# A change to a kernel

A Trainium2 kernel in raw Bass. Each change is traced through the code before it is run; then its result is given, and at the end why.

## The inputs

From the reference program:

~~~python
kernel_name = 'mk_gnn_ffn_d1_gnn_r8_b8a4d5'
~~~

The reference program's inputs, by name, type and shape:

~~~text
x: float32 [1250, 768]
src: int32 [41250]
dst: int32 [41250]
L0_gnn_W1: float32 [768, 768]
L0_gnn_att_src1: float32 [768]
L0_gnn_att_dst1: float32 [768]
L0_gnn_b1: float32 [768]
L0_gnn_W2: float32 [768, 768]
L0_gnn_att_src2: float32 [768]
L0_gnn_att_dst2: float32 [768]
L0_gnn_b2: float32 [768]
L0_ffn_Wqkv: float32 [768, 2304]
L0_ffn_Wproj: float32 [768, 768]
L0_ffn_Wrouter: float32 [768, 8]
L0_ffn_W1: float32 [8, 768, 384]
L0_ffn_W2: float32 [8, 384, 768]
L0_ffn_ln1_g: float32 [768]
L0_ffn_ln1_b: float32 [768]
L0_ffn_ln2_g: float32 [768]
L0_ffn_ln2_b: float32 [768]
~~~

## The kernel

This version passes the check below. Parts that the changes do not touch are left out, as marked.

~~~python
import math
import numpy as np
import concourse.bass as bass
from concourse import mybir
from contextlib import ExitStack
N = 1250
P = 125
T = N // P
D = 768
KD = D // 128
HALF = D // 2
EDGES = 41250
H = 12
HD = D // H
NE = 8
FF = 384
# ... lines 17 to 21 left out
GQ = 250
# ... lines 23 to 26 left out
BANK = 512
S = 128
TILES = (2 * N + NE * (S - 1)) // S
ROW = D + NE
# ... lines 31 to 104 left out
        self.eng, self.sem, self.base, self.turn, self.n = eng, sem, 0, 0, 0
    def did(self, ins):
        ins.then_inc(self.sem, 1)
        self.n += 1
    def wait(self):
        self.eng.wait_ge(self.sem, self.turn + (self.base + self.n))
    def loop(self, i, per):
        self.base, self.n, self.turn, self.per = self.base + self.n, 0, i * per, per
    def end(self, turns):
        assert self.n == self.per, (self.n, self.per)
        self.base, self.n, self.turn = self.base + turns * self.per, 0, 0
def build(nc, x, src, dst, gw1, gas1, gad1, gb1, gw2, gas2, gad2, gb2,
# ... lines 117 to 130 left out
    def put(name, shape, dt, at=None):
        n = int(np.prod(shape[1:])) * size[dt]
        n = (n + 31) // 32 * 32
        if at is None:
            at = top[0]
            top[0] += n
        put.end = at + n
        assert base + put.end <= nc.sbuf_usable_end, (name, put.end)
        return nc.alloc_sbuf_tensor_at(name, shape, dt, offset=base + at)
    ident = put("ident", [128, 128], f32)
# ... lines 141 to 148 left out
    MROW = top[0]
# ... lines 150 to 152 left out
    mrow = put("mrow", [T, P], f32r, at=MROW)
    assert put.end <= top[0]
    mcol = put("mcol", [P, 2, T], f32)
# ... lines 156 to 226 left out
    digit = put("digit", [128, 3, NCOLS], f32, at=put.end)
# ... lines 228 to 237 stand in the diff
    XT = FREE
    xthi = put("xthi", [128, KD, N], f32r, at=XT)
    xtlo = put("xtlo", [128, KD, N], f32r, at=put.end)
    VAT = put.end
    val = put("val", [P, H // 2, T, 128], f32, at=VAT)
# ... lines 243 to 245 left out
    q2 = put("q2", [128, 2, N], f32r, at=put.end)
# ... lines 247 to 251 left out
    wqst = put("wqst", [128, 2, KD, 128], f32, at=put.end)
# ... lines 253 to 262 stand in the diff
    oxlo = put("oxlo", [128, 2, D - 18], f32r, at=put.end)
# ... lines 264 to 266 left out
    wrst = put("wrst", [128, KD, NE], f32, at=put.end)
# ... lines 268 to 273 stand in the diff
    ythi = put("ythi", [128, KD, P], f32r, at=put.end)
    ytlo = put("ytlo", [128, KD, P], f32r, at=put.end)
    RINGS_END = put.end
    xg = put("xg", [S, 2, ROW], f32, at=RINGS)
# ... lines 278 to 310 left out
    index = put("index", [S, 2, TILES], i32, at=put.end)
    later = put("later", [S, 2, TILES], f32, at=put.end)
# ... lines 313 to 320 stand in the diff
    eslot = put("eslot", [S, TILES], i32, at=put.end)
    reach = put("reach", [S, TILES, NE + 1], f32, at=put.end)
    w1hi = put("w1hi", [128, 2, KD, FF], f32r, at=XT)
    w1lo = put("w1lo", [128, 2, KD, FF], f32r, at=put.end)
# ... lines 325 to 339 left out
    with ctx:
        ps = ctx.enter_context(nc.psum_tensor("ps", [128, 8 * BANK], f32))
        sems = {}
        def sem(name):
            if name not in sems:
                sems[name] = ctx.enter_context(nc.semaphore(name))
            return sems[name]
        def bank(b, rows=128, cols=BANK):
            return ps[0:rows, b * BANK:b * BANK + cols]
# ... lines 349 to 367 left out
        def alone(eng):
            eng.sem_inc(sem("passed"), 1)
# ... lines 370 to 379 left out
        def load_split_sp(sp, n, dram, stage, chunks):
            for k in chunks:
                if k >= 2:
                    sp.wait_ge(sem("w_lo"), KD * n + k - 1)
                sp.dma_start(stage[:, k % 2, :], dram[k * 128:(k + 1) * 128, :]).then_inc(sem(f"w_in{k % 2}"), 16)
        def split_act(act, n, stage, hi, chunks=range(KD)):
            for k in chunks:
                act.wait_ge(sem(f"w_in{k % 2}"), 16 * (KD // 2 * n + k // 2 + 1))
                act.activation(hi[:, k, :], stage[:, k % 2, :], ACT.Copy).then_inc(sem("w_hi"), 1)
        def split_pool(pool, n, stage, hi, lo, chunks=range(KD)):
            for k in chunks:
                pool.wait_ge(sem("w_hi"), KD * n + k + 1)
# ... lines 392 to 408 left out
            last.then_inc(sem("tile_raw"), 1)
# ... lines 410 to 415 left out
                pe.wait_ge(sem("tile_yfree"), T + t + 1)
# ... lines 417 to 422 left out
            last.then_inc(sem("tile_y"), 1)
# ... lines 424 to 439 left out
            act.wait_ge(sem("tile_raw"), T + t + 3)
            act.wait_ge(sem("tile_y"), T + t + 1)
            act.activation(halves(txhi2[:, t % 2, :]), two(0, 128, 3 * P), ACT.Relu).then_inc(sem("tile_hi"), 1)
        def result2(act, t):
            act.wait_ge(sem("tile_y"), T + t + 3)
# ... lines 445 to 491 left out
                .then_inc(sem("tile_yfree"), 1)
# ... lines 493 to 518 left out
            dve.wait_ge(sem("w_hi"), KD + k + 1)
# ... lines 520 to 565 left out
        def v_turn(pe, t):
# ... lines 567 to 574 left out
            last.then_inc(sem("tile_raw"), 1)
        def v_half(pe, t, h):
            u = t % 2
            if t == h == 0:
                pe.wait_ge(sem("w_lo"), 3 * KD)
            if h == 0:
                pe.wait_ge(sem("tile_lo"), 2 * T + t + 3)
                if t < 2:
                    pe.wait_ge(sem("agg_read"), 2 * T + t + 1)
                else:
# ... lines 585 to 591 stand in the diff
            act.wait_ge(sem("tile_raw"), 2 * T + t + 3)
            act.activation(xthi[:, :, t * P:(t + 1) * P].rearrange("p (a k) c -> p a k c", a=2),
                           two(t % 2 * 2, 128, 3 * P).rearrange("p a (k c) -> p a k c", k=3), ACT.Copy).then_inc(sem("tile_hi"), 1)
        def v_out(act, t):
            act.wait_ge(sem("tile_y"), 2 * T + t + 3)
            act.activation(val[:, :, t, :].rearrange("p (a r) c -> p a r c", a=2),
                           two(4 + 2 * (t % 2), P, HALF).rearrange("p a (r c) -> p a r c", c=128), ACT.Copy)\
                .then_inc(sem("tile_yfree"), 1)
        def v_lower(dve, t):
            dve.wait_ge(sem("tile_hi"), 2 * T + t + 1)
            dve.tensor_tensor(xtlo[:, :, t * P:(t + 1) * P].rearrange("p (a k) c -> p a k c", a=2),
                              two(t % 2 * 2, 128, 3 * P).rearrange("p a (k c) -> p a k c", k=3),
                              xthi[:, :, t * P:(t + 1) * P].rearrange("p (a k) c -> p a k c", a=2).bitcast(f32),
                              ALU.subtract).then_inc(sem("tile_lo"), 1)
# ... lines 606 to 624 left out
        def source_row1(act, n):
# ... lines 626 to 628 left out
            act.activation(srow[0:k, 0:rows], ps[0:k, SPARE:SPARE + rows], ACT.Copy).then_inc(sem("agg_esb"), 1)
# ... lines 630 to 639 left out
        def product_score1(dve, k):
            if k == 0:
                dve.wait_ge(sem("att_in"), 32)
            dve.wait_ge(sem("w_hi"), k + 1)
# ... lines 644 to 683 left out
            pe.wait_ge(sem("tile_yfree"), T * (n + 1) + 1)
            sums(0, 0, range(T - 1))
            pe.wait_ge(sem("tile_yfree"), T * (n + 1) + 2)
# ... lines 687 to 734 left out
        def leaky(dve, n, t):
            dve.wait_ge(sem("agg_raw"), t + (T * n + 1))
            if n == 0 and t == 1:
                dve.wait_ge(sem("tile_y"), T + 2)
# ... lines 739 to 759 left out
        def agg_dve(dve, order, n, before, finish, after):
            def maximum(t):
                far_max(dve, order, n, t)
                shift_sum(dve, order, n, t)
                shift(dve, order, n, t)
            def step(k):
# ... lines 766 to 783 left out
            maximum(2)
            for k in range(T + 3):
                step(k)
            dve.wait_ge(sem("agg_w"), T * (n + 1))
# ... lines 788 to 793 stand in the diff
        NUM_AT = ((8, 13, 18, 22), (9, 13, 18, 22))
# ... lines 795 to 800 stand in the diff
        def by_pool(j):
# ... lines 802 to 808 left out
        def attention_pe(pe):
            pe.sem_inc(sem("pv"), PV0)
            def project(p, between=None, ahead=None):
                pe.wait_ge(sem("wq_lo"), p + 2)
                if not isinstance(p, int):
                    pe.wait_ge(sem("m_set"), 3 * p)
                for m in range(2):
                    for c, (at, n) in enumerate(CHUNKS):
                        if m:
# ... lines 818 to 826 left out
            def rough(p, e, t):
                if t == 0:
                    pe.wait_ge(sem("q_lo"), 2 * p + e + 1)
# ... lines 830 to 858 stand in the diff
                    o = ps[0:P, (3 + b) * BANK + z * GQ:(3 + b) * BANK + (z + 1) * GQ]
                    pe.matmul(o, kst[:, e, kt * P:(kt + 1) * P], qst[:, e, g * GQ:(g + 1) * GQ],
                              start=True, stop=False)
                    last = pe.matmul(o, k2[:, e, kt * P:(kt + 1) * P], q2[:, e, g * GQ:(g + 1) * GQ],
                                     start=False, stop=True)
                last.then_inc(sem("st"), 1)
            def weighted(p, e, j):
# ... lines 866 to 868 left out
                if kp == 0:
                    pe.wait_ge(sem("o_row"), 2 * NG * p + (NG * e + g + 1))
                    if not (isinstance(p, int) and p == H // 2 - 1 and NG * e + g >= NG + 2):
# ... lines 872 to 887 stand in the diff
                for j in range(LAG):
                    scores(p, e, j)
# ... lines 890 to 897 stand in the diff
                    scores(p, e, j)
                    aside(j - 0.5)
                    weighted(p, e, j - LAG)
                    aside(j)
# ... lines 902 to 904 left out
            def pair(p, last):
                head(p, 0, (p, 1))
                if not last:
                    tail(p, 0, (UNITS - 3, UNITS - 2))
                    project(p + 1, lambda: tail(p, 0, (UNITS - 1,)), lambda: start(p, 1))
                    head(p, 1, (p + 1, 0))
                    start(p + 1, 0, lambda j: weighted(p, 1, UNITS - LAG + j))
                else:
                    start(p, 1, lambda j: weighted(p, 0, UNITS - LAG + j))
                    head(p, 1, None)
                    tail(p, 1)
            for i in range(T - 2):
                v_turn(pe, i + 1)
                v_half(pe, i // 2, i % 2)
            v_turn(pe, T - 1)
            v_half(pe, T // 2 - 1, 0)
            pe.wait_ge(sem("tile_lo"), 3 * T + 2)
            project(0)
# ... lines 923 to 934 stand in the diff
        def attention_act(act):
            def split_qk(p):
                act.wait_ge(sem("wq_in"), 32 * p + 32)
                if not isinstance(p, int) or p > 0:
                    act.wait_ge(sem("qk_raw"), 6 * p)
                act.activation(wqhi[:, :, :, :].rearrange("p m k c -> p (m k c)"),
                               wqst[:, :, :, :].rearrange("p m k c -> p (m k c)"), ACT.Copy).then_inc(sem("wq_hi"), 1)
            def set_raw(p, chunks=range(6)):
                if (not isinstance(p, int) or p > 0) and chunks[0] == 0:
                    act.wait_ge(sem("qk_split"), 2 * p)
                for j in chunks:
# ... lines 946 to 948 left out
                    act.activation(raw[:, m, at:at + n], bank(c, 128, n), ACT.Copy).then_inc(sem("raw_set"), 1)
            def set_k(p, e):
                r = 64 * e
                act.wait_ge(sem("raw_set"), 6 * p + 6)
                act.wait_ge(sem("q_hi"), 2 * p + e + 1)
                act.activation(kst[64 - r:128 - r, e, :], raw[r:r + 64, 1, :], ACT.Copy).then_inc(sem("kst_set"), 1)
            def set_q(p, e):
                r = 64 * e
                act.activation(q2[r:r + 64, e, :], qst[r:r + 64, e, :].bitcast(f32), ACT.Copy).then_inc(sem("q2_set"), 1)
            def set_m(p, e, i):
                r = 64 * (1 - e)
                act.wait_ge(sem("m_raw"), 3 * p + (2 * e + i + 1))
                if i == 0:
# ... lines 962 to 971 stand in the diff
                    act.wait_ge(sem("v_set"), 2 * p + 2)
                b = (6 + (NG * e + g) % 2) * BANK
                act.activation(outt[64 * e:64 * e + HD, ds(p, 1), g * GQ:(g + 1) * GQ].rearrange("c o q -> c (o q)"),
                               ps[0:HD, b:b + GQ], ACT.Copy).then_inc(sem("o_part"), 1)
            def exps(p, e, between):
                for j in range(UNITS):
# ... lines 978 to 980 left out
                    act.activation(prhi[:, n % RING, :], bank(3 + n % 3, P, 2 * GQ), ACT.Exp, scale=float(HD) ** -0.5)
                    wait_lo(act, p, e, j - place(e, j)[1])
                    act.activation(prob[:, n % 3, :], bank(3 + n % 3, P, 2 * GQ), ACT.Exp, scale=float(HD) ** -0.5)\
                        .then_inc(sem("exp"), 1)
# ... lines 985 to 994 stand in the diff
                else:
                    for k in range(KD):
                        (steps, more)[k // 3][5 * (k % 3) + 9] = lambda k=k: split_act(act, 3, wpst, wphi, (k,))
                for g, j in enumerate(NUM_AT[0]):
                    steps[j] = lambda g=g: numerators(p, 0, g)
                if not isinstance(p, int) or p > 0:
                    steps[4] = lambda: numerators(p - 1, 1, NG - 1)
                exps(p, 0, steps)
                if not last:
                    for g, j in enumerate(NUM_AT[1]):
                        more[j] = lambda g=g: numerators(p, 1, g)
                    set_raw(p + 1, (0,))
                    numerators(p, 0, NG - 1)
                    set_raw(p + 1, range(1, 5))
                else:
                    more[4] = lambda: numerators(p, 0, NG - 1)
                    for t in range(2):
                        more[O_HI_AT[t]] = lambda t=t: o_hi(act, t)
                exps(p, 1, more)
            act.sem_inc(sem("exp"), 3)
            act.sem_inc(sem("o_part"), 2)
            for t in range(T // 2 - 1):
# ... lines 1017 to 1019 left out
                v_out(act, t)
                if t == 2:
                    split_qk(0)
            set_raw(0)
# ... lines 1024 to 1034 stand in the diff
            pair(H // 2 - 1, True)
        def lower_part(eng, p, e, j, done):
# ... lines 1037 to 1047 left out
        def attention_dve(dve, order):
            dve.sem_inc(sem("o_row"), 2)
            dve.sem_inc(sem("pr_lo"), 3)
            dve.wait_ge(sem("set_pool"), HEADS_CLEAR)
            def split(p, e, step):
                r = 64 * e
                if step == 0:
                    dve.wait_ge(sem("raw_set"), 6 * p + 3)
                    if not isinstance(p, int) or p > 0:
                        dve.wait_ge(sem("st"), PAIR * p + (UNITS * e - UNITS))
                    dve.tensor_copy(qst[r:r + 64, e, :], raw[r:r + 64, 0, :]).then_inc(sem("q_hi"), 1)
                elif step == 1:
                    dve.wait_ge(sem("raw_set"), 6 * p + 6)
                    dve.tensor_copy(kst[r:r + 64, e, :], raw[r:r + 64, 1, :]).then_inc(sem("k_hi"), 1)
                elif step == 2:
                    dve.wait_ge(sem("q_hi"), 2 * p + e + 1)
                    dve.tensor_tensor(qst[64 - r:128 - r, e, :], raw[r:r + 64, 0, :], qst[r:r + 64, e, :].bitcast(f32),
                                      ALU.subtract).then_inc(sem("q_lo"), 1)
                else:
                    dve.wait_ge(sem("k_hi"), 2 * p + e + 1)
                    dve.tensor_tensor(k2[r:r + 64, e, :], raw[r:r + 64, 1, :], kst[r:r + 64, e, :].bitcast(f32),
                                      ALU.subtract).then_inc(sem("qk_split"), 1)
            def maximum(p, e, t):
                dve.wait_ge(sem("rough"), 20 * p + (10 * e + t + 1))
                dve.tensor_reduce(mcol[:, e, t:t + 1], ps[0:P, 0:N], AX.X, ALU.max, negate=True).then_inc(sem("max"), 1)
            def pv_done(p, e, g):
                dve.wait_ge(sem("pv"), PAIR * p + (UNITS * e + 5 * g + 5 + PV0))
                if e == g == 0:
                    dve.wait_ge(sem("v_set"), 2 * p + 2)
# ... lines 1077 to 1079 left out
            def outputs(p, e, g):
                b = pv_done(p, e, g)
                dve.tensor_copy(zt[64 * e:64 * e + HD, g * GQ:(g + 1) * GQ], ps[HD:2 * HD, b:b + GQ]).then_inc(sem("o_row"), 1)
            def last_outputs(p, g):
# ... lines 1084 to 1088 left out
                dve.tensor_tensor(heads(p, 1, g), ps[0:HD, b:b + GQ], z, ALU.mult).then_inc(sem("o_row"), 1)
# ... lines 1090 to 1093 left out
            def quotients(p, g, both):
                order.wait()
                dve.wait_ge(sem("o_part"), 2 * NG * p + (g + 3))
                dve.tensor_tensor(heads(p, 0, g), heads(p, 0, g), zt[0:HD, g * GQ:(g + 1) * GQ], ALU.mult)
                if both:
                    last = dve.tensor_tensor(heads(p - 1, 1, g), heads(p - 1, 1, g), zt[HD:2 * HD, g * GQ:(g + 1) * GQ], ALU.mult)
                if isinstance(p, int) and p == H // 2 - 1 and g >= len(LAST_AT):
                    last.then_inc(sem("late_rows"), 1)
# ... lines 1102 to 1109 stand in the diff
                        ending(OUT_AT[e].index(j))
                    if j in steps:
                        steps[j]()
            def turn(p, both):
                steps = {LOWER_QK_AT[m]: lambda m=m: lower_qk(dve, p + 1, m) for m in range(2)}
                steps[LOWER_K2_AT] = lambda: split(p, 1, 3)
                head(p, 0, (p, 1), steps, lambda g: outputs(p, 0, g))
                for g in range(NG):
                    if g == 2:
                        outputs(p, 0, NG - 1)
                    inverse(p, g, both)
                    quotients(p, g, both)
                split(p + 1, 0, 0)
                split(p + 1, 0, 2)
                head(p, 1, (p + 1, 0), {SPLIT_AT: lambda: split(p + 1, 0, 1), SPLIT_AT + 1: lambda: split(p + 1, 0, 3)},
                     lambda g: outputs(p, 1, g))
                for step in (0, 2, 1):
                    split(p + 1, 1, step)
                outputs(p, 1, NG - 1)
            def last_turn(p):
                head(p, 0, (p, 1), {LOWER_K2_AT: lambda: split(p, 1, 3)}, lambda g: outputs(p, 0, g))
                outputs(p, 0, NG - 1)
                steps = {j: lambda g=g: inverse(p, g, True) for g, j in enumerate(LAST_AT)}
                steps.update({j + 2: lambda g=g: quotients(p, g, True) for g, j in enumerate(LAST_AT)})
                steps.update({j: lambda t=t: o_lo(dve, t) for t, j in enumerate(O_LO_AT)})
                head(p, 1, None, steps, lambda g: last_outputs(p, g))
                last_outputs(p, NG - 1)
                for g in range(len(LAST_AT), NG):
                    inverse(p, g, True)
                    quotients(p, g, True)
# ... lines 1140 to 1148 stand in the diff
                turn(i + 1, True)
            order.end(H // 2 - 2)
            last_turn(H // 2 - 1)
        def o_hi(act, t):
            if t >= 2:
                act.wait_ge(sem("o_y"), t - 1)
            act.wait_ge(sem("o_row"), NG * (H - 1) + (t // 2 + 3))
# ... lines 1156 to 1165 left out
        def o_pe(pe):
            def product(t):
                u = t % 2
                if t == 0:
                    pe.wait_ge(sem("exp"), PAIR * H // 2 + 3)
                if t == 1:
                    pe.wait_ge(sem("o_row"), NG * H + 2)
                pe.wait_ge(sem("o_lo"), t + 1)
                if t >= 2:
                    pe.wait_ge(sem("o_read"), t - 1)
# ... lines 1176 to 1183 left out
            def turn(t):
                if t == T - 1:
                    pe.wait_ge(sem("n2_row"), T)
                else:
                    pe.wait_ge(sem("n2_row"), t + 1)
                if t >= 1:
                    pe.wait_ge(sem("rows_lo"), t)
                for k in range(KD):
                    if t == T - 1 and k == KD // 2:
                        last.then_inc(sem("tile_raw"), 1)
                        pe.wait_ge(sem("n2_row"), T + 1)
                    at = k // 3 * BANK + k % 3 * P
                    last = pe.transpose(ps[:, at:at + P], xnr[:, t % 2, k * 128:(k + 1) * 128], ident[0:P, 0:P])
                last.then_inc(sem("rows_raw"), 1)
# ... lines 1198 to 1218 left out
            pe.wait_ge(sem("o_read"), T - 1)
# ... lines 1220 to 1238 left out
        def experts_pe(pe):
            def turn(j):
                pe.wait_ge(sem(f"g_in{j % 4}"), 16 * (j // 4 + 1))
                pe.wait_ge(sem("rows_lo"), T + j)
                for k in range(KD):
                    at = k // 3 * BANK + k % 3 * S
                    last = pe.transpose(ps[:, at:at + S], rows(j)[:, k * 128:(k + 1) * 128], ident[:, :])
                last.then_inc(sem("rows_raw"), 1)
# ... lines 1247 to 1293 left out
        def _(sp):
# ... lines 1295 to 1324 left out
            def weights2(k):
                if k < 2:
                    sp.wait_ge(sem("tile_y"), T + 2)
# ... lines 1328 to 1330 left out
                sp.dma_start(wst[:, k % 2, :], gw2[k * 128:(k + 1) * 128, :]).then_inc(sem(f"w_in{k % 2}"), 16)
# ... lines 1332 to 1335 left out
            def row_in(t):
# ... lines 1337 to 1341 left out
                else:
                    sp.wait_ge(sem("tile_raw"), T + t + 1)
# ... lines 1344 to 1365 left out
            sp.wait_ge(sem("tile_y"), 2 * T + 2)
# ... lines 1367 to 1377 left out
            def v_in(t):
                if t >= 3:
                    sp.wait_ge(sem("tile_raw"), 2 * T + t)
# ... lines 1381 to 1383 left out
            def load_qk(p):
                sp.wait_ge(sem("wq_lo"), p + 1)
                for m in range(2):
                    sp.dma_start(wqst[:, m, :, :], wqkv.rearrange("(k r) c -> r k c", r=128)[:, :, ds(m * D + p * 128, 128)])\
                        .then_inc(sem("wq_in"), 16)
# ... lines 1389 to 1395 stand in the diff
            for t in range(T - 2):
# ... lines 1397 to 1408 left out
            def m_row(p, e):
                r = 64 * (1 - e)
                tiles = TURNED_M[1 - e][0]
                sp.wait_ge(sem("m_set"), 3 * p + (2 * e + 1))
                sp.dma_start(q2[r:r + 1, e, 0:tiles * P].bitcast(f32).rearrange("o (t c) -> o t c", t=tiles),
                             mrow[0:tiles, :].bitcast(f32)).then_inc(sem("m_in"), 16)
# ... lines 1415 to 1425 left out
            sp.wait_ge(sem("qk_raw"), 6 * (H // 2))
# ... lines 1427 to 1433 left out
            sp.dma_start(row2[:, 0, :], bcast(ln2g)).then_inc(sem("lnrow_in"), 16)
            sp.wait_ge(sem("w_lo"), 4 * KD)
# ... lines 1436 to 1451 stand in the diff
            sp.dma_start(xg_d.rearrange("(t p) c -> p t c", p=P)[:, :, D:ROW], gate[:, :, :]).then_inc(sem("gates_out"), 16)
# ... lines 1453 to 1464 left out
        def _(pool):
# ... lines 1466 to 1470 left out
            pool.sem_inc(sem("set_pool"), 1)
# ... lines 1472 to 1477 left out
            pool.sem_inc(sem("set_pool"), 1)
            order.did(pool.iota(iota[:, :], [[1, COUNTS_IN_ROW]], base=0, channel_multiplier=0, allow_small_or_imprecise_dtypes=True))
            order.wait()
            pool.sem_inc(sem("set_pool"), 1)
# ... lines 1482 to 1490 left out
            pool.sem_inc(sem("set_pool"), 1)
# ... lines 1492 to 1500 left out
            pool.sem_inc(sem("set_pool"), 1)
            pool.sem_inc(sem("wq_lo"), 1)
            def set_v(p, e, part):
                values = val[:, ds(p, 1), :, HD * e:HD * (e + 1)].rearrange("p o t c -> p (o t) c")
# ... lines 1505 to 1515 stand in the diff
                    if by_pool(j):
                        lower_part(pool, p, e, j, "pr_lo_pool")
                    if j in steps:
                        steps[j]()
            pool.sem_inc(sem("pr_lo_pool"), 3)
            pool.wait_ge(sem("agg_sum"), 2 * T + 2)
            order.did(pool.memset(q2[:, :, :].bitcast(f32), 0.0))
# ... lines 1523 to 1525 left out
            order.did(pool.memset(k2[64:65, 0, :].bitcast(f32), 1.0))
# ... lines 1527 to 1541 stand in the diff
            head(H // 2 - 1, 0, steps)
            head(H // 2 - 1, 1, more)
# ... lines 1544 to 1563 left out
            pool.sem_inc(sem("route_consts"), 1)
            for t in range(T):
                u = t % 2
                pool.wait_ge(sem("o_read"), t + 1)
# ... lines 1568 to 1591 left out
            pool.sem_inc(sem("marked"), 1)
# ... lines 1593 to 1607 left out
        def _(pe):
            pe.sem_inc(sem("tile_raw"), 2)
            pe.sem_inc(sem("tile_y"), 2)
# ... lines 1611 to 1626 left out
                last.then_inc(sem("tile_raw"), 1)
# ... lines 1628 to 1632 left out
                            pe.wait_ge(sem("w_hi"), k + 1)
# ... lines 1634 to 1642 left out
                    last.then_inc(sem("tile_y"), 1)
# ... lines 1644 to 1647 left out
                    pe.wait_ge(sem("tile_yfree"), t + 1)
# ... lines 1649 to 1654 left out
                    last.then_inc(sem("tile_y"), 1)
# ... lines 1656 to 1672 left out
            def tile_all(j):
                pe.wait_ge(sem("cnt_read"), j + 1)
                for h in range(DIGITS):
# ... lines 1676 to 1678 left out
                    def turn(r, first, last):
                        for u in range(8):
                            pe.wait_ge(sem("ohg_ready"), r * 8 + (ALL_STEPS * c + u + 1))
                            pe.matmul(bank(3, P, PACK), ohdg[:, u % 4, :], ohsg[:, u % 4, :],
                                      start=first and u == 0, stop=last and u == 7).then_inc(sem("ohg_free"), 1)
# ... lines 1684 to 1709 left out
                                    pe.wait_ge(sem("tile_yfree"), T + 1 + (i > 0))
# ... lines 1711 to 1733 left out
        def _(act):
# ... lines 1735 to 1753 left out
                act.wait_ge(sem("tile_raw"), t + 1)
# ... lines 1755 to 1759 left out
                act.wait_ge(sem("tile_raw"), t + 3)
                if t in SOURCES_AT:
                    source_row1(act, SOURCES_AT.index(t))
                act.wait_ge(sem("tile_y"), t + 1)
                act.activation(halves(txhi[:, t % 2, :]), two(0, 128, 3 * P), ACT.Copy).then_inc(sem("tile_hi"), 1)
            def result1(t):
                act.wait_ge(sem("tile_y"), t + 3)
# ... lines 1767 to 1781 left out
                act.activation(whi2[:, k, :], wst[:, k % 2, :], ACT.Copy).then_inc(sem("w_hi"), 1)
# ... lines 1783 to 1790 left out
                act.activation(whi[:, k, :], wall[:, k, :], ACT.Copy).then_inc(sem("w_hi"), 1)
# ... lines 1792 to 1874 left out
            def ahead(k):
                if k == 2:
# ... lines 1877 to 1883 stand in the diff
                    v_higher(act, 1)
# ... lines 1885 to 1888 left out
            def last_hi():
                act.wait_ge(sem("logit_raw"), T - 1)
                act.wait_ge(sem("tile_raw"), 3 * T + 3)
# ... lines 1892 to 1906 left out
            act.activation(wrhl[:, :, 0:NE], wrst[:, :, :], ACT.Copy).then_inc(sem("route_act"), 1)
# ... lines 1908 to 1916 left out
            def split_w1(j):
# ... lines 1918 to 1920 left out
                act.activation(w1hi[:, j % 2, :, :].rearrange("p k c -> p (k c)"),
                               w1all[:, ds(e, 1), :, :].rearrange("p o k c -> p (o k c)"), ACT.Copy).then_inc(sem("w1_hi"), 1)
# ... lines 1923 to 1937 left out
            def gelu(j):
# ... lines 1939 to 1941 left out
                act.activation(gel[:, :], bank(2, S, FF), ACT.Gelu).then_inc(sem("gelu"), 1)
            def ht_hi(j):
# ... lines 1944 to 1946 left out
                act.activation(hthi[:, :, :].rearrange("p f c -> p (f c)"), bank(3, 128, KF * S), ACT.Copy).then_inc(sem("ht_hi"), 1)
# ... lines 1948 to 1955 left out
            act.wait_ge(sem("w1_in"), 16 * NE)
# ... lines 1957 to 1982 left out
        def _(dve):
            order = Order(dve, sem("dve_order"))
            dve.sem_inc(sem("tile_lo"), 2)
            dve.sem_inc(sem("tile_yfree"), 2)
# ... lines 1987 to 2018 left out
                dve.wait_ge(sem("w_hi"), k + 1)
# ... lines 2020 to 2037 left out
                    .then_inc(sem("tile_yfree"), 1)
# ... lines 2039 to 2047 left out
                dve.wait_ge(sem("w_hi"), KD + k + 1)
# ... lines 2049 to 2069 left out
            def tile_all(j):
                for h in range(DIGITS):
                    c = DIGITS * j + h
                    nodes = iota[:, :].rearrange("p (c four) -> p c four", four=DIGITS)[:, :, h]
                    def turn(r, first):
                        for u in range(8):
                            dve.wait_ge(sem("ohg_free"), r * 8 + (ALL_STEPS * c + u + 5))
                            if first and u == 0:
                                s_col = d_col = selfc[:, j:j + 1]
                            else:
                                q = r * 8 + (u - 1)
                                s_col, d_col = edge[:, 0, ds(q, 1)], edge[:, 1, ds(q, 1)]
                            dve.tensor_scalar(ohdg[:, u % 4, :], iota[:, j * P:(j + 1) * P], d_col, None, ALU.is_equal)
                            dve.tensor_scalar(ohsg[:, u % 4, :], nodes, s_col, None, ALU.is_equal).then_inc(sem("ohg_ready"), 1)
# ... lines 2084 to 2203 left out
            dve.tensor_scalar(flag[0:1, 0:1], ps[0:1, 2 * BANK:2 * BANK + 1], 0.0, None, ALU.is_gt).then_inc(sem("start_dve"), 1)
# ... lines 2205 to 2216 left out
            with dve.Else():
                order.n = at_branch
                dve.memset(ps[0:P, 2 * BANK:4 * BANK], 0.0).then_inc(sem("cleared"), 1)
# ... lines 2220 to 2244 left out
            def finish2(t, u):
# ... lines 2246 to 2248 left out
                dve.sem_inc(sem("agg_read"), 1)
                dve.sem_inc(sem("x1_row"), 1)
# ... lines 2251 to 2261 left out
                    dve.wait_ge(sem(f"xres_in{u}"), 32 * ((k - 2) // 2 + 1))
                    order.did(dve.tensor_tensor(xres[:, u, :], xres[:, u, :], brow[:, :], ALU.add))
# ... lines 2264 to 2270 stand in the diff
                if k in (T, T + 1):
# ... lines 2272 to 2283 left out
            def residual(t):
# ... lines 2285 to 2292 left out
                dve.sem_inc(sem("o_read"), 1)
                moments(row, u, 0, "c")
            def last_residual():
# ... lines 2296 to 2305 left out
                dve.sem_inc(sem("o_read"), 1)
# ... lines 2307 to 2316 left out
            def last_lo():
                dve.wait_ge(sem("tile_hi"), 3 * T + 1)
                dve.tensor_tensor(ytlo[:, 0:3, :], bank(0, 128, 3 * P).rearrange("p (k c) -> p k c", k=3),
                                  ythi[:, 0:3, :].bitcast(f32), ALU.subtract).then_inc(sem("tile_lo"), 1)
                dve.wait_ge(sem("rows_hi"), T)
                dve.tensor_tensor(ytlo[:, 3:KD, :], bank(1, 128, 3 * P).rearrange("p (k c) -> p k c", k=3),
                                  ythi[:, 3:KD, :].bitcast(f32), ALU.subtract).then_inc(sem("rows_lo"), 1)
            def top(t):
# ... lines 2325 to 2329 left out
                dve.sem_inc(sem("logit_read"), 1)
# ... lines 2331 to 2390 left out
            tiles, cum, first, limit = (ecol[:, c, :] for c in range(4))
# ... lines 2392 to 2531 left out
~~~

## The check

Each version is built for the chip and then run in the instruction-level simulator with its race detector on. The run must end, and the outputs must be finite and agree with the reference within bounds. A version can fail by a data race, a semaphore race, a deadlock, NaN or inf, wrong values, a read of memory that it has not written, or a refusal by the build. The simulator fills memory that was never written with NaN and refuses most reads of bytes that still belong to an earlier tile.

## Change 1, to the kernel above

~~~diff
--- before.py
+++ after.py
@@ -228,10 +228,10 @@
     xres = put("xres", [P, 2, D], f32, at=W2AT)
     xab = put("xab", [P, D], f32, at=put.end)
     xnb = put("xnb", [P, D], f32, at=put.end)
-    wvhi = put("wvhi", [128, KD, D], f32r, at=put.end)
     WVAT = put.end
-    wvst = put("wvst", [128, KD, D], f32, at=WVAT)
-    wvlo = put("wvlo", [128, KD, D], f32r, at=WVAT)
+    wv = put("wv", [128, 2, 2, KD, HALF], f32r, at=WVAT)
+    wvs = put("wvs", [128, 2, 2, KD, HALF], f32, at=WVAT)
+    VTIN = put.end
     vtin = put("vtin", [P, 3, D], f32, at=put.end)
     lnrow = put("lnrow", [P, 2, D], f32, at=ATT)
     GRAPH_TOP = top[0]
@@ -253,10 +253,13 @@
     prob = put("prob", [P, 3, 2 * GQ], f32, at=put.end)
     prhi = put("prhi", [P, RING, 2 * GQ], f32r, at=put.end)
     prlo = put("prlo", [P, RING, 2 * GQ], f32r, at=put.end)
-    vhi = put("vhi", [P, 2, T, 128], f32r, at=put.end)
-    vlo = put("vlo", [P, 2, T, HD], f32r, at=put.end)
+    vhi1 = put("vhi1", [P, T, 128], f32r, at=put.end)
+    vlo1 = put("vlo1", [P, T, HD], f32r, at=put.end)
     zt = put("zt", [128, N], f32, at=put.end)
-    ATT_END = put.end
+    assert put.end <= VTIN
+    vhi0 = put("vhi0", [P, T, 128], f32r, at=VTIN)
+    vlo0 = put("vlo0", [P, T, HD], f32r, at=put.end)
+    vhi, vlo = (vhi0, vhi1), (vlo0, vlo1)
     wphi = put("wphi", [128, KD, D], f32r, at=XT)
     wplo = put("wplo", [128, KD, D], f32r, at=put.end)
     oxhi = put("oxhi", [128, 2, D - 18], f32r, at=put.end)
@@ -268,6 +271,7 @@
     wrhl = put("wrhl", [128, KD, 2 * NE], f32r, at=put.end)
     assert put.end <= VAT
     w1all = put("w1all", [128, NE, KD, FF], f32, at=HEADS)
+    xain1 = put("xain1", [P, D], f32, at=put.end - 4 * KD * FF)
     RINGS = put.end
     accr = put("accr", [P, 2, D], f32, at=RINGS)
     xnr = put("xnr", [P, 2, D], f32, at=put.end)
@@ -313,8 +317,7 @@
     twice = put("twice", [P, T], f32, at=put.end)
     marked = put("marked", [P, 2, T], f32, at=put.end)
     mark16 = put("mark16", [P, 2 * T], f16, at=put.end)
-    xain1 = put("xain1", [P, D], f32, at=max(ATT_END, put.end))
-    xg3 = put("xg3", [S, ROW], f32, at=put.end - 4 * D)
+    xg3 = put("xg3", [S, ROW], f32, at=put.end)
     gslot = put("gslot", [S, TILES], f32, at=put.end)
     gjunk = put("gjunk", [S, 2, NE], f32, at=put.end)
     upto = put("upto", [S, NE], i32, at=put.end)
@@ -585,7 +588,7 @@
                     pe.wait_ge(sem("tile_yfree"), 2 * T + t + 1)
             for k in range(KD):
                 last = three(pe, bank(4 + 2 * u + h, P, HALF), xthi[:, k, t * P:(t + 1) * P], xtlo[:, k, t * P:(t + 1) * P],
-                             wvhi[:, k, h * HALF:(h + 1) * HALF], wvlo[:, k, h * HALF:(h + 1) * HALF], k == 0, k == KD - 1)
+                             wv[:, h, 0, k, :], wv[:, h, 1, k, :], k == 0, k == KD - 1)
             if h == 1:
                 last.then_inc(sem("tile_y"), 1)
         def v_higher(act, t):
@@ -788,6 +791,7 @@
         PV0 = UNITS + RING
         PAIR = 2 * UNITS
         ROUGH_AT = ((3, 5, 7, 9, 11, 13, 15, 17, 19, 21), (6, 8, 9.5, 11, 12.5, 14, 15.5, 17, 20, 21.5))
+        FIRST_ROUGH_AT, FIRST_MAXIMA_AT = (2.5,) + ROUGH_AT[0][1:], 4
         OUT_AT = ((9, 13, 19, 23), (8, 14, 19, 23))
         MAXIMA_AT = ((23,), (18.5, 23))
         TURNED_M = ((T,), (8, T))
@@ -795,6 +799,12 @@
         O_HI_AT, O_LO_AT = (18, 21), (20, 24)
         LAST_AT = (1, 5, 10)
         SPLIT_AT, SET_K_AT, SET_Q_AT, SPLIT_QK_AT, LOWER_QK_AT, LOWER_K2_AT = 2, (0, 3), 7, 9, (12, 14), 17
+        def first(p, e):
+            return isinstance(p, int) and p == 0 and e == 0
+        def maxima_bank(p, e, i):
+            return (3, 7)[i] if first(p, e) else 0
+        def rough_at(p, e):
+            return FIRST_ROUGH_AT if first(p, e) else ROUGH_AT[e]
         def place(e, j):
             n = UNITS * e + j
             return n % 3, 2 if n < 2 else 3
@@ -830,29 +840,31 @@
                     pe.wait_ge(sem("k_hi"), 2 * p + e + 1)
                     pe.wait_ge(sem("kst_set"), 2 * p + e + 1)
                     pe.wait_ge(sem("raw_set"), 6 * p + 6)
-                    if e == 1:
+                    if e == 1 and not first(p, 0):
                         pe.wait_ge(sem("m_set"), 3 * p + 2)
                 else:
                     pe.wait_ge(sem("max"), 20 * p + 10 * e + t)
-                    if e == 0 and t == TURNED_M[1][0]:
+                    if e == 0 and t == TURNED_M[1][0] and not first(p, e):
                         pe.wait_ge(sem("m_set"), 3 * p + 1)
                 for c, (a, b) in enumerate(((0, 512), (512, 1024), (1024, N))):
                     last = pe.matmul(bank(c, P, b - a), qst[:, e, t * P:(t + 1) * P],
                                      kst[:, e, a:b], start=True, stop=True)
                 last.then_inc(sem("rough"), 1)
             def maxima(p, e, i):
-                tiles = TURNED_M[1 - e][i]
+                tiles, b = TURNED_M[1 - e][i], maxima_bank(p, e, i) * BANK
                 pe.wait_ge(sem("max"), 20 * p + 10 * e + tiles)
                 if i == 0:
-                    last = pe.transpose(ps[0:tiles, 0:P], mcol[:, e, 0:tiles], ident[0:P, 0:P])
+                    last = pe.transpose(ps[0:tiles, b:b + P], mcol[:, e, 0:tiles], ident[0:P, 0:P])
                 else:
                     for t in range(TURNED_M[1 - e][0], T):
-                        at = (t - TURNED_M[1 - e][0]) * P
+                        at = b + (t - TURNED_M[1 - e][0]) * P
                         last = pe.transpose(ps[0:1, at:at + P], mcol[:, e, t:t + 1], ident[0:P, 0:P])
                 last.then_inc(sem("m_raw"), 1)
             def scores(p, e, j):
                 g, kp = j // 5, j % 5
                 b, ago = place(e, j)
+                if first(p, e) and j * GQ == 5 * TURNED_M[1][0] * P:
+                    pe.wait_ge(sem("m_set"), 2)
                 pe.wait_ge(sem("exp"), PAIR * p + (UNITS * e + j - ago + 1 + 3))
                 for z in range(2):
                     kt = 2 * kp + z
@@ -872,16 +884,18 @@
                         pe.wait_ge(sem("o_part"), 2 * NG * p + (NG * e + g + 1))
                 if j == 0:
                     pe.wait_ge(sem("v_set"), 2 * p + e + 1)
+                if j == 5 and first(p, e):
+                    pe.wait_ge(sem("m_set"), 2)
                 b = (6 + (NG * e + g) % 2) * BANK
                 for z in range(2):
                     kt = 2 * kp + z
                     hi, lo = prhi[:, r, z * GQ:(z + 1) * GQ], prlo[:, r, z * GQ:(z + 1) * GQ]
-                    pe.matmul(ps[:, b:b + GQ], vhi[:, e, kt, :], hi, start=kt == 0, stop=False)
-                    pe.matmul(ps[0:HD, b:b + GQ], vlo[:, e, kt, :], hi, start=False, stop=False)
-                    last = pe.matmul(ps[:, b:b + GQ], vhi[:, e, kt, :], lo, start=False, stop=kt == T - 1)
+                    pe.matmul(ps[:, b:b + GQ], vhi[e][:, kt, :], hi, start=kt == 0, stop=False)
+                    pe.matmul(ps[0:HD, b:b + GQ], vlo[e][:, kt, :], hi, start=False, stop=False)
+                    last = pe.matmul(ps[:, b:b + GQ], vhi[e][:, kt, :], lo, start=False, stop=kt == T - 1)
                 last.then_inc(sem("pv"), 1)
             def start(p, e, between=lambda j: None):
-                pe.wait_ge(sem("m_set"), 3 * p + (e + 2))
+                pe.wait_ge(sem("m_set"), 1 if first(p, e) else 3 * p + (e + 2))
                 pe.wait_ge(sem("m_in"), 32 * p + (16 * e + 16))
                 pe.wait_ge(sem("qk_split"), 2 * p + (e + 1))
                 pe.wait_ge(sem("q2_set"), 2 * p + (e + 1))
@@ -890,8 +904,10 @@
                     between(j)
             def head(p, e, other):
                 def aside(at):
-                    if other is not None and at in ROUGH_AT[e]:
-                        rough(*other, ROUGH_AT[e].index(at))
+                    if other is not None and at in rough_at(p, e):
+                        rough(*other, rough_at(p, e).index(at))
+                    if first(p, e) and at == FIRST_MAXIMA_AT:
+                        maxima(0, 0, 1)
                     if other is not None and at in MAXIMA_AT[e]:
                         maxima(*other, MAXIMA_AT[e].index(at))
                 for j in range(LAG, UNITS):
@@ -923,12 +939,12 @@
             v_half(pe, T // 2 - 1, 1)
             for t in range(T):
                 rough(0, 0, t)
+                if t == T - 1:
+                    pe.wait_ge(sem("tile_yfree"), 3 * T + 1)
+                    start(0, 0)
+                v_half(pe, (T + t) // 2, t % 2)
                 if t == TURNED_M[1][0] - 1:
                     maxima(0, 0, 0)
-                v_half(pe, (T + t) // 2, t % 2)
-            maxima(0, 0, 1)
-            pe.wait_ge(sem("tile_yfree"), 3 * T + 2)
-            start(0, 0)
             with pe.Fori(0, H // 2 - 1) as p:
                 pair(p, False)
             pair(H // 2 - 1, True)
@@ -962,10 +978,10 @@
                     if e == 1 or not isinstance(p, int) or p > 0:
                         act.wait_ge(sem("m_in"), 32 * p + 16 * e)
                     tiles = TURNED_M[1 - e][0]
-                    act.activation(mrow[0:tiles, :], bank(0, tiles, P), ACT.Copy).then_inc(sem("m_set"), 1)
+                    act.activation(mrow[0:tiles, :], bank(maxima_bank(p, e, i), tiles, P), ACT.Copy).then_inc(sem("m_set"), 1)
                 else:
                     at = P * TURNED_M[1 - e][0]
-                    act.activation(q2[r:r + 1, e, at:N], bank(0, 1, N - at), ACT.Copy).then_inc(sem("m_set"), 1)
+                    act.activation(q2[r:r + 1, e, at:N], bank(maxima_bank(p, e, i), 1, N - at), ACT.Copy).then_inc(sem("m_set"), 1)
             def numerators(p, e, g):
                 act.wait_ge(sem("pv"), PAIR * p + (UNITS * e + 5 * g + 5 + PV0))
                 if e == g == 0:
@@ -985,10 +1001,15 @@
                     if j in between:
                         between[j]()
             def pair(p, last):
-                steps = {SET_K_AT[0]: lambda: set_k(p, 1), SET_Q_AT: lambda: set_q(p, 1), MAXIMA_AT[0][0]: lambda: set_m(p, 1, 0)}
+                steps = {SET_Q_AT: lambda: set_q(p, 1), MAXIMA_AT[0][0]: lambda: set_m(p, 1, 0)}
                 more = {}
+                if first(p, 0):
+                    steps[1] = lambda: v_out(act, T - 1)
+                    steps[math.ceil(FIRST_MAXIMA_AT) + 1] = lambda: set_m(0, 0, 1)
+                else:
+                    steps[SET_K_AT[0]] = lambda: set_k(p, 1)
                 if not last:
-                    steps[SPLIT_QK_AT] = lambda: split_qk(p + 1)
+                    steps[6 if first(p, 0) else SPLIT_QK_AT] = lambda: split_qk(p + 1)
                     more = {LAG - 1: lambda: set_raw(p + 1, (5,)), SET_K_AT[1]: lambda: set_k(p + 1, 0),
                             SET_Q_AT: lambda: set_q(p + 1, 0), math.ceil(MAXIMA_AT[1][0]): lambda: set_m(p + 1, 0, 0),
                             MAXIMA_AT[1][1]: lambda: set_m(p + 1, 0, 1)}
@@ -1024,11 +1045,11 @@
             set_k(0, 0)
             v_out(act, T // 2 - 1)
             set_q(0, 0)
-            for t in range(T // 2, T):
-                if t == T - 1:
+            for t in range(T // 2, T - 1):
+                if t == T - 2:
                     set_m(0, 0, 0)
                 v_out(act, t)
-            set_m(0, 0, 1)
+            set_k(0, 1)
             pair(0, False)
             with act.Fori(0, H // 2 - 2) as i:
                 pair(i + 1, False)
@@ -1102,8 +1123,8 @@
             def head(p, e, other, steps, ending):
                 for j in range(UNITS):
                     for at in (j - 0.5, j):
-                        if other is not None and at in ROUGH_AT[e]:
-                            maximum(*other, ROUGH_AT[e].index(at))
+                        if other is not None and at in rough_at(p, e):
+                            maximum(*other, rough_at(p, e).index(at))
                     if not by_pool(j):
                         lower_part(dve, p, e, j, "pr_lo")
                     if j in OUT_AT[e]:
@@ -1140,9 +1161,10 @@
             for step in range(4):
                 split(0, 0, step)
             for t in range(T):
+                if t == T - 1:
+                    for step in (0, 2, 1):
+                        split(0, 1, step)
                 maximum(0, 0, t)
-            for step in (0, 2, 1):
-                split(0, 1, step)
             turn(0, False)
             with dve.Fori(0, H // 2 - 2) as i:
                 order.loop(i, NG)
@@ -1389,7 +1411,7 @@
             x_in(0)
             x_in(1)
             for k in range(KD):
-                sp.dma_start(wvst[:, k, :], wqkv[k * 128:(k + 1) * 128, 2 * D:3 * D]).then_inc(sem(f"w_in{k % 2}"), 16)
+                sp.dma_start(wvs[:, :, 1, k, :], wqkv[k * 128:(k + 1) * 128, 2 * D:3 * D].rearrange("r (h c) -> r h c", h=2)).then_inc(sem(f"w_in{k % 2}"), 16)
             sp.wait_ge(sem("scored"), scores2(T, 0))
             sp.dma_start(lnrow[:, 0, :], bcast(ln1g)).then_inc(sem("lnrow_in"), 16)
             sp.dma_start(lnrow[:, 1, :], bcast(ln1b)).then_inc(sem("lnrow_in"), 16)
@@ -1436,16 +1458,20 @@
             sp.dma_start(row2[:, 1, :], bcast(ln2b)).then_inc(sem("lnrow_in"), 16)
             leave(sp, "sync")
             enter(sp, "sync", PH_ATT)
+            def w1_in(e):
+                sp.dma_start(w1all[:, e, :, :], w1.rearrange("e (k r) f -> e r k f", r=128)[e, :, :, :]).then_inc(sem("w1_in"), 16)
             for t in range(T):
                 u = t % 2
-                if t < NE:
-                    sp.dma_start(w1all[:, t, :, :], w1.rearrange("e (k r) f -> e r k f", r=128)[t, :, :, :]).then_inc(sem("w1_in"), 16)
+                if t < NE - 1:
+                    w1_in(t)
                 if t + 2 < T:
                     sp.wait_ge(sem("o_read"), t + 1)
                     residual_in(t + 2)
                 sp.wait_ge(sem("n2_row"), t + 1 if t < T - 1 else T + 1)
                 for a, b in CUTS:
                     sp.dma_start(xg_d[t * P + a:t * P + b, 0:D], xnr[a:b, u, :]).then_inc(sem(f"xg_out{u}"), 16)
+            sp.wait_ge(sem("o_read"), T)
+            w1_in(NE - 1)
             for u in range(2):
                 sp.wait_ge(sem(f"xg_out{u}"), 16 * T)
             sp.wait_ge(sem("route_dve"), GATES)
@@ -1505,11 +1531,11 @@
                 if part == 0:
                     pool.wait_ge(sem("pv"), PAIR * p + (UNITS * e - UNITS + PV0))
                     alone(pool)
-                    pool.tensor_copy(vhi[:, e, :, 0:HD], values).then_inc(sem("v_hi"), 1)
+                    pool.tensor_copy(vhi[e][:, :, 0:HD], values).then_inc(sem("v_hi"), 1)
                 else:
                     pool.wait_ge(sem("v_hi"), 2 * p + (e + 1))
                     alone(pool)
-                    pool.tensor_tensor(vlo[:, e, :, :], values, vhi[:, e, :, 0:HD].bitcast(f32), ALU.subtract)\
+                    pool.tensor_tensor(vlo[e][:, :, :], values, vhi[e][:, :, 0:HD].bitcast(f32), ALU.subtract)\
                         .then_inc(sem("v_set"), 1)
             def head(p, e, steps):
                 for j in range(UNITS):
@@ -1527,15 +1553,32 @@
             order.did(pool.memset(k2[0:1, 1, :].bitcast(f32), 1.0))
             order.wait()
             pool.sem_inc(sem("set_pool"), 1)
-            pool.wait_ge(sem("tile_y"), 3 * T + 2)
-            order.did(pool.memset(vhi[:, :, :, HD:].bitcast(f32), 1.0))
-            order.wait()
-            pool.wait_ge(sem("tile_yfree"), 3 * T + 2)
-            set_v(0, 0, 0)
-            set_v(0, 0, 1)
-            with pool.Fori(0, H // 2 - 1) as p:
-                head(p, 0, {0: lambda: set_v(p, 1, 0), 5: lambda: set_v(p, 1, 1)})
+            def first_values(a, b):
+                order.wait()
+                order.did(pool.tensor_copy(vhi0[:, a:b, 0:HD], val[:, 0, a:b, 0:HD]))
+                order.wait()
+                alone(pool)
+                order.did(pool.tensor_tensor(vlo0[:, a:b, :], val[:, 0, a:b, 0:HD], vhi0[:, a:b, 0:HD].bitcast(f32), ALU.subtract))
+                order.wait()
+            def last_values():
+                pool.wait_ge(sem("tile_yfree"), 3 * T + 2)
+                first_values(T - 1, T)
+                pool.sem_inc(sem("v_hi"), 1)
+                pool.sem_inc(sem("v_set"), 1)
+            def ones_set():
+                order.did(pool.memset(vhi1[:, :, HD:].bitcast(f32), 1.0))
+                order.wait()
+                set_v(0, 1, 0)
+            pool.wait_ge(sem("tile_raw"), 3 * T + 2)
+            order.did(pool.memset(vhi0[:, :, HD:].bitcast(f32), 1.0))
+            pool.wait_ge(sem("tile_yfree"), 3 * T + 1)
+            first_values(0, T - 1)
+            def turn(p, steps):
+                head(p, 0, steps)
                 head(p, 1, {0: lambda: set_v(p + 1, 0, 0), 5: lambda: set_v(p + 1, 0, 1)})
+            turn(0, {0: last_values, 2: ones_set, 5: lambda: set_v(0, 1, 1)})
+            with pool.Fori(0, H // 2 - 2) as i:
+                turn(i + 1, {0: lambda: set_v(i + 1, 1, 0), 5: lambda: set_v(i + 1, 1, 1)})
             steps, more = {0: lambda: set_v(H // 2 - 1, 1, 0), 5: lambda: set_v(H // 2 - 1, 1, 1)}, {}
             for k in range(KD):
                 (steps, more)[k // 3][5 * (k % 3) + 10] = lambda k=k: split_pool(pool, 3, wpst, wphi, wplo, (k,))
@@ -1877,7 +1920,7 @@
                     for m in range(2):
                         act.wait_ge(sem(f"w_in{m}"), 16 * (KD // 2 * 3))
                 if 0 <= k - 2 < KD:
-                    act.activation(wvhi[:, k - 2, :], wvst[:, k - 2, :], ACT.Copy).then_inc(sem("w_hi"), 1)
+                    act.activation(wv[:, :, 0, k - 2, :], wvs[:, :, 1, k - 2, :], ACT.Copy).then_inc(sem("w_hi"), 1)
                 if k == T:
                     v_higher(act, 0)
                 if k == T + 1:
@@ -2264,7 +2307,7 @@
             def after2(k):
                 if 0 <= k - 3 < KD:
                     dve.wait_ge(sem("w_hi"), KD * 2 + k - 2)
-                    dve.tensor_tensor(wvlo[:, k - 3, :], wvst[:, k - 3, :], wvhi[:, k - 3, :].bitcast(f32),
+                    dve.tensor_tensor(wv[:, :, 1, k - 3, :], wvs[:, :, 1, k - 3, :], wv[:, :, 0, k - 3, :].bitcast(f32),
                                       ALU.subtract).then_inc(sem("w_lo"), 1)
                 if T - 3 <= k < T:
                     v_affine(dve, k - (T - 3))
~~~

### Trace

1. The diff, hunk by hunk.
 - `wvhi`/`wvst`/`wvlo` become `wv`/`wvs`, `[128, 2, 2, KD, HALF]`; `VTIN` names the place of `vtin`.
 - `vhi`/`vlo` split per head; `vhi0`, `vlo0` lie on `vtin`; an assert bounds `zt` by `VTIN`.
 - `xain1` moves into the last slot of `w1all`; `xg3` gets its own space.
 - `v_half` reads `wv`.
 - New `FIRST_ROUGH_AT`, `FIRST_MAXIMA_AT`, `first`, `maxima_bank`, `rough_at`.
 - PE `rough`, `maxima`, `scores`, `weighted`, `start`, `head`: waits on `m_set`, banks 3 and 7 for the first maxima.
 - PE main: `start(0, 0)` before the last `v_half`; `maxima(0, 0, 1)` removed from there.
 - ACT `set_m`, `pair` and main: `set_m(0, 0, 1)` and `v_out(T - 1)` move into the steps of `pair(0)`; `set_k(0, 1)` goes before it.
 - DVE: `rough_at`, and `split(0, 1, ...)` before the last maximum.
 - SP: value-weight load, late `w1_in(7)`.
 - Pool: first values in two parts, loop peeled to `turn(0)` plus `Fori(0, H // 2 - 2)`.
 - ACT/DVE weight splits use `wv`.

2. Weights. The old space was 2·6·768·4 = 36864 bytes; the new is 2·2·6·384·4 = 36864. Staging is index 1 of the second axis, the high part index 0. The DMA destination `wvs[:, :, 1, k, :]` is [128, 2, 384], matching `"r (h c) -> r h c"`. The DVE subtraction writes over its own input exactly, as `wvlo` over `wvst` did. `v_half` reads `wv[:, h, 0, k, :]` and `wv[:, h, 1, k, :]`, both written under that name. Closed.

3. `vhi0` is 10·128·4 = 5120 bytes and `vlo0` 10·64·4 = 2560, together 7680 of the 9216 in `vtin`. Does the Pool memset meet a transpose still reading `vtin`? Pool waits `tile_raw` ≥ 3T + 2 = 32: the seed of 2 plus three passes of 10, so the last `v_turn` is complete. `v_half` reads `xthi`/`xtlo`, not `vtin`. Closed by `pool.wait_ge(sem("tile_raw"), 3 * T + 2)`.

4. `xain1` takes 3072 of the 6·384·4 = 9216 bytes of slot 7. The load of that slot now follows `sp.wait_ge(sem("o_read"), T)`. The residual readers are partly left out; nothing printed contradicts this.

5. PE before the loop. At t = 7: `rough(0,0,7)`, `v_half(8, 1)`, then `maxima(0, 0, 0)` into bank 3, giving `m_raw` = 1. At t = 8: `rough(0,0,8)`, `v_half(9, 0)` in bank 6. At t = 9: `rough(0,0,9)`, wait for `tile_yfree` 31 (`v_out(8)` done, banks 4 and 5 free), `start(0, 0)`, then `v_half(9, 1)` in bank 7. Is bank 3 free for the first scores? `start` with Python 0 waits `m_set` ≥ 1, and that increment is on the activation that reads bank 3. Closed.

6. Does ACT reach that `set_m(0, 0, 0)`? It is issued ahead of `v_out(8)` and waits `m_raw` 1, which step 5 gives without needing `v_out(8)`. `v_half(9, 0)` needs `tile_yfree` 30, that is `v_out(7)`, issued earlier. `set_k(0, 1)` needs `q_hi` 2, from DVE's `split(0, 1, 0)`, which follows maximum 8 and precedes maximum 9. No cycle up to here.

7. Could the first exponentials overwrite weights that `v_half(9, 1)` still reads? They follow scores issued after `v_half(9, 0)`, and the Trainium skill's TensorE page says matmuls complete in program order, so half 0 is free. Whether `prhi` stops short of half 1 depends on addresses in left-out lines; the sum cannot be formed. `vhi1` is written only in `ones_set`, after `last_values` waits `tile_yfree` 32, so it is safe.

8. Where is `maxima(0, 0, 1)` issued now? Only in PE's `head`: `if first(p, e) and at == FIRST_MAXIMA_AT: maxima(0, 0, 1)`. `first` is `isinstance(p, int) and p == 0 and e == 0`. What `p` does PE's `head` get? The main part ends with the unchanged lines
 `with pe.Fori(0, H // 2 - 1) as p:` / `pair(p, False)`, then `pair(H // 2 - 1, True)`.
 So pair 0 runs as the first trip of a runtime loop. Is the loop variable an `int`? The code itself separates the two: `if not isinstance(p, int): pe.wait_ge(sem("m_set"), 3 * p)` and slices by `ds(p, 1)`. ACT and DVE trace pair 0 with literal 0 and loop over `H // 2 - 2` trips; Pool was peeled to match in this diff. PE was not. Hence `first(p, e)` is False in the body, and the literal call has p = 5, where it is False too.

9. Consequences on PE in trip p = 0, head e = 0. `rough_at` returns `ROUGH_AT[0]`, whose first entry is 3, and `maxima(0, 0, 1)` is not emitted anywhere. At j = 3, `aside(3)` calls `rough(p, 1, 0)`. There `if e == 1 and not first(p, 0):` is True, so PE waits `m_set` ≥ 3·0 + 2 = 2.

10. Who can raise `m_set` to 2? Its increments are in ACT's `set_m`. `set_m(0, 0, 0)` gave 1. The next is `set_m(0, 0, 1)`, placed at `steps[math.ceil(FIRST_MAXIMA_AT) + 1]` = step 5 of `exps(0, 0)`. It first runs `act.wait_ge(sem("m_raw"), 3 * p + (2 * e + i + 1))`, i.e. `m_raw` ≥ 2. `m_raw` is 1. Its increments come from `maxima`, and PE's next one is `maxima(p, 1, 0)` at `MAXIMA_AT[0]` = 23, behind the blocked `rough` at 3.

11. Could a seed of `m_raw` or `m_set` break the cycle? Before the change `start(0, 0)` waited `m_set` ≥ 0 + 0 + 2, exactly the two first `set_m` calls, and `set_m(0,0,0)` waited `m_raw` ≥ 1, its own transpose. Those counts fit unseeded semaphores. Nor can ACT skip ahead: its queue is strict FIFO, and the wait at step 5 holds everything after it. Whether ACT even gets to step 5 does not matter, since PE issues nothing further.

12. Remaining places, briefly. DVE's `turn(0)` uses `FIRST_ROUGH_AT`, with the same ten entries as `ROUGH_AT[0]`, so it would wait on `rough` 11 and stop. Pool's `last_values` finishes, since `v_out(9)` at step 1 frees `tile_yfree` 32, so `weighted(0, 0, 0)` gets its `v_set` and is not the blocker. The guard in `scores` at j = 20 and that in `weighted` at j = 5 also vanish in the loop body, but they lie past the stop.

13. Weighing. The missing `maxima(0, 0, 1)` is certain on every schedule: PE waits for `m_set` 2, ACT for `m_raw` 2, each behind the other. The one open address question in step 7 is only possible and cannot be settled from the printed lines. The forecast is a deadlock in the first trip of the attention loop.

Verdict before the run: it deadlocks (chance of passing: 4 in 100).

### Result

The version deadlocked.

~~~text
DeadlockException: Deadlock detected!
simulate(): machine quiescent with 18 timeline(s) still parked — deadlock:
  core 0 I-14363: parked on SemWait { wait: SyncWait { sync_type: semaphore, id: 207, ant_name: Some("st"), wait_mode: sem_ge_imm, wait_value: Some(5), wait_reg: None }, receive_overhead_ns: 4 }
  core 0 I-25990: parked on SemWait { wait: SyncWait { sync_type: semaphore, id: 202, ant_name: Some("rough"), wait_mode: sem_ge_imm, wait_value: Some(11), wait_reg: None }, receive_overhead_ns: 7 }
  core 0 I-548: parked on SemWait { wait: SyncWait { sync_type: semaphore, id: 137, ant_name: Some("m_set"), wait_mode: sem_ge_reg, wait_value: None, wait_reg: Some("SP_tmp_545") }, receive_overhead_ns: 0 }
  core 0 I-835: parked on SemWait { wait: SyncWait { sync_type: semaphore, id: 167, ant_name: Some("exp"), wait_mode: sem_ge_imm, wait_value: Some(8), wait_reg: None }, receive_overhead_ns: 8 }
[cut]
~~~

## Trying a fix

Steps 8 to 11 found it. The first `rough(p, 1, 0)` parks on `m_set` 2; DVE's `rough` 11 and ACT's `st` 5, for unit 4, follow. PE's own entry is likely in the cut part. PE's pair 0 must be literal, with `project(1)` and `rough(0, 1, 0)` still ordered.

~~~diff
--- before.py
+++ after.py
@@ -821,5 +821,5 @@
             def project(p, between=None, ahead=None):
                 pe.wait_ge(sem("wq_lo"), p + 2)
-                if not isinstance(p, int):
+                if not isinstance(p, int) or p > 0:
                     pe.wait_ge(sem("m_set"), 3 * p)
                 for m in range(2):
@@ -841,5 +841,7 @@
                     pe.wait_ge(sem("kst_set"), 2 * p + e + 1)
                     pe.wait_ge(sem("raw_set"), 6 * p + 6)
-                    if e == 1 and not first(p, 0):
+                    if e == 1 and first(p, 0):
+                        pe.wait_ge(sem("max"), T)
+                    elif e == 1:
                         pe.wait_ge(sem("m_set"), 3 * p + 2)
                 else:
@@ -946,6 +948,7 @@
                 if t == TURNED_M[1][0] - 1:
                     maxima(0, 0, 0)
-            with pe.Fori(0, H // 2 - 1) as p:
-                pair(p, False)
+            pair(0, False)
+            with pe.Fori(0, H // 2 - 2) as i:
+                pair(i + 1, False)
             pair(H // 2 - 1, True)
         def attention_act(act):
~~~

A literal pair 0 issues `maxima(0, 0, 1)` at 4, so `m_raw` 2 and `m_set` 2 arrive before `weighted` unit 5. The patched `project(1)` keeps its wait for `m_set` 3, and `max` 10 keeps `rough(0, 1, 0)` off banks that maximum 9 reads. Trips total 1 + 4 + 1. The risks are `prhi` overlapping `wv` while `v_half(9, 1)` reads it, and left-out lines of `project` that may depend on `isinstance`. Neither can be settled from printed lines. Chance of passing: 74 in 100.

The patched version failed with a data race.

~~~text
RaceCondition: Single-core race (core 0)
WRITE(w1all_150) without proper synchronization with prior op READ(accr_152) that updates sum_out0 to 80, but this WRITE only waited on sum_out0 >= 64. Both are SDMA packets (numbered per (queue, engine) ring, over the whole run, in the order their producers registered them): prior is packets on SWDGE queue 0 (qPoolDynamic) engines 0,1,2,3,4,5,6,7,8,9,10,11,12,13,14,15 (#8 on engine 0); current is packets on HWDGE queue of SP (qSPDynamicHW) engines 0,1,2,3,4,5,6,7,8,9,10,11,12,13,14,15 (#267 on engine 0): different DMA queues, and nothing but a waited semaphore orders packets across queues. Re [cut]
[cut]
~~~

### A second try, on top of the first

The first fault is gone, and one that it hid shows. The message sets SP's write of `w1all` against a Pool-queue read of `accr`, which ends with `sum_out0` at 80 where only 64 was waited for; its end is cut. `w1all` ends in a slot of 9216 bytes. The new `xain1` starts that slot and leaves `put.end` 3072 bytes into it, so the next line, `RINGS = put.end`, lies 6144 bytes too low. `accr`, 2 × 768 × 4 = 6144 bytes per partition, fills the rest, and the late `w1_in(NE - 1)` overwrites it. `xg`, also at `RINGS`, would overlay those weights too. A longer SP wait would leave that second overlap. The repair takes `RINGS` before `xain1`, which keeps its place.

~~~diff
--- before.py
+++ after.py
@@ -272,6 +272,6 @@
     assert put.end <= VAT
     w1all = put("w1all", [128, NE, KD, FF], f32, at=HEADS)
-    xain1 = put("xain1", [P, D], f32, at=put.end - 4 * KD * FF)
     RINGS = put.end
+    xain1 = put("xain1", [P, D], f32, at=RINGS - 4 * KD * FF)
     accr = put("accr", [P, 2, D], f32, at=RINGS)
     xnr = put("xnr", [P, 2, D], f32, at=put.end)
~~~

`RINGS` is again the end of `w1all`, as before the change, so `accr` and `xg` leave slot 7. `xain1` keeps its address, and its readers are likely covered by `o_read` at T. Ring tiles rise by 6144 bytes to their old places; `xg3` needs no more than the old `xain1` arrangement took, so the total should fit. The remaining risk is a left-out early writer meeting `vhi0` or the attention tiles, or a later fault not yet reached. Chance of passing: 82 in 100.

The patched version passed the check.

The runs confirm both causes: the first patch ended the deadlock, the second the race; the patched version was not run on a chip. The last patch cures the overlap, adds no wait, and keeps `xain1` in slot 7 and the late `w1_in(NE - 1)`. The first patch keeps the early `start(0, 0)`. Its added waits, on `max` and in `project(1)`, were not tested alone and are not proven. That `o_read` at T covers every reader of `xain1` rests on left-out lines; the last run reported no race there.

## Why change 1 failed

The deciding rule comes from the code: tracing selects branches by `isinstance(p, int)`, so a loop variable that is not an `int` never meets `first(p, e)`. Before the change `maxima(0, 0, 1)` stood ahead of PE's loop. A chip would hang too (not run): the debugging page of the Trainium skill names unsatisfiable semaphore waits.

The second rule: `put` resets `put.end` even for a tile placed inside another. Before, nothing stood between `w1all` and `RINGS`.

The trace in hindsight. Step 8 decided it, with step 9's wait.

Step 4 is false in "nothing printed contradicts this": it tests `xain1` alone and misses that `RINGS`, read from `put.end` after it, moves down into slot 7. The first try's run showed that this overlap fails by itself once the deadlock is gone.

Step 12 is false in "the same ten entries": the first entry is 2.5, not 3.

Step 13 is false in "ACT for `m_raw` 2": ACT likely parked earlier, on `st`, as PE's four scores end before step 5. The circle is as sure, since ACT cannot reach the transpose's reader either.

Step 13's "one open address question" also passes over the overlap that step 4 missed, which the printed lines settle. Step 7 is false in "written only in `ones_set`": later `set_v` calls with e = 1 write `vhi1` too, but none before it, so its conclusion stands. Its question about `prhi` rests on left-out lines; the last run reported no race there.

To carry over. When special handling of a first trip is selected by `isinstance(p, int)`, check that each engine whose code makes that test, not only some, traces that trip with a literal. Also recompute every `put.end` read after an insertion.
